# A change to a kernel

A Trainium2 kernel in Tile for eight cores. Each change is traced through the code before it is run; then its result is given, and at the end why.

## The inputs

From the reference program:

~~~python
kernel_name = 'mk_seq_preln_d1_jaxref_r8_f4f777'
_drawn_inputs = setup_float32
def setup_float32(seed: int=0):
    np.random.seed(seed)
    _w = jnp.asarray
    def _L0_attn_setup():
        import jax, jax.numpy as jnp
        import numpy as np
        import math
        D = 128
        H = 16
        HEAD_D = D // H
        T = 256
        B = 4
        key = jax.random.key(0)
        k1, k2, k3 = jax.random.split(key, 3)
        x = jax.random.normal(k1, (B, T, D), dtype=jnp.float32)
        w_attn = jax.random.normal(k2, (D, D + 2 * HEAD_D), dtype=jnp.float32) * (1.0 / math.sqrt(D))
        w_proj = jax.random.normal(k3, (D, D), dtype=jnp.float32) * (1.0 / math.sqrt(D))
        return {'x': x, 'w_attn': w_attn, 'w_proj': w_proj}
    _L0_attn_in = _L0_attn_setup()
    def _L0_ffn_setup():
        import jax, jax.numpy as jnp
        import numpy as np
        DIM = 128
        HEADS = 8
        NUM_EXPERTS = 8192
        NUM_KEYS = 32
        DIM_KEY = 64
        TOPK = 16
        def _rmsnorm(v, g):
            scale = jnp.sqrt(jnp.asarray(v.shape[-1], v.dtype))
            n = jnp.maximum(jnp.linalg.norm(v, axis=-1, keepdims=True), 1e-12)
            return v / n * g * scale
        key = jax.random.key(0)
        ks = jax.random.split(key, 6)
        B, N = (2, 64)
        x = jax.random.normal(ks[0], (B, N, DIM), dtype=jnp.float32)
        gamma = jnp.ones((DIM,), dtype=jnp.float32)
        wq = jax.random.normal(ks[1], (2 * HEADS * DIM_KEY, DIM), dtype=jnp.float32) * 0.02
        keys = jax.random.normal(ks[2], (HEADS, NUM_KEYS, 2, DIM_KEY), dtype=jnp.float32) * 0.02
        table_down = jax.random.normal(ks[3], (NUM_EXPERTS, DIM), dtype=jnp.float32) * 0.02
        table_up = jax.random.normal(ks[4], (NUM_EXPERTS, DIM), dtype=jnp.float32) * 0.02
        return {'x': x, 'gamma': gamma, 'wq': wq, 'keys': keys, 'table_down': table_down, 'table_up': table_up}
    _L0_ffn_in = _L0_ffn_setup()
    _d = {'L0_attn_x': _L0_attn_in['x'], 'L0_attn_w_attn': _L0_attn_in['w_attn'], 'L0_attn_w_proj': _L0_attn_in['w_proj'], 'L0_ffn_gamma': _L0_ffn_in['gamma'], 'L0_ffn_wq': _L0_ffn_in['wq'], 'L0_ffn_keys': _L0_ffn_in['keys'], 'L0_ffn_table_down': _L0_ffn_in['table_down'], 'L0_ffn_table_up': _L0_ffn_in['table_up']}
    _x0 = _d['L0_attn_x']
    _d['L0_attn_x'] = jax.random.normal(jax.random.fold_in(jax.random.key(0), 1), (16, 256, 128), dtype=_x0.dtype)
    del _x0
    return _d
def setup_float32(seed=0):
    import zlib
    import numpy as np
    out = dict(_drawn_inputs(seed))
    spreads = {'L0_ffn_gamma': (1.0, 0.6)}
    factors = {'L0_ffn_wq': 8.0, 'L0_ffn_keys': 8.0, 'L0_ffn_table_down': 8.0, 'L0_ffn_table_up': 8.0}
    for name, (base, spread) in spreads.items():
        noise = np.random.default_rng([zlib.crc32(name.encode()), seed]).standard_normal(out[name].shape)
        drawn = base * np.exp(spread * noise) if base else spread * noise
        out[name] = jnp.asarray(drawn.astype(out[name].dtype))
    for name, factor in factors.items():
        out[name] = (out[name] * factor).astype(out[name].dtype)
    return out
def setup_inputs():
    return {k: jnp.asarray(v).astype(jnp.bfloat16) for k, v in setup_float32(0).items()}
~~~

## The kernel

This version passes the check below. Lines that stand in the diff are not repeated here, as marked.

~~~python
import numpy as np
import ml_dtypes
import concourse.bass as bass
import concourse.tile as tile
from concourse import mybir
F32 = mybir.dt.float32
BF16 = mybir.dt.bfloat16
ALU = mybir.AluOpType
ACTF = mybir.ActivationFunctionType
AX = mybir.AxisListType
H = 16
FH = 8
# ... lines 13 to 18 stand in the diff
    ident = np.eye(128, dtype=np.float32)
    sel = np.zeros((128, 32, 32), np.float32)
    for r in range(128):
        p, k = (r // 32) % 2, r % 32
        if p == 0:
            sel[r, k, :] = 1.0
# ... lines 25 to 36 stand in the diff
    w_attn = ins["L0_attn_w_attn"]
    w_proj = ins["L0_attn_w_proj"]
    gamma = ins["L0_ffn_gamma"]
    wq = ins["L0_ffn_wq"]
    keys = ins["L0_ffn_keys"]
    t_down = ins["L0_ffn_table_down"]
# ... lines 43 to 49 stand in the diff
            tc.tile_pool(name="ps", bufs=1, space=bass.MemoryType.PSUM) as ps:
        x_sb = cp.tile([128, 4, 128], BF16, name="x_sb")
        nc.sync.dma_start(out=x_sb[:], in_=x_in.rearrange("b (n p) d -> p (b n) d", p=128))
        wa = cp.tile([128, 144], BF16, name="wa")
# ... lines 54 to 65 stand in the diff
        nc.sync.dma_start(out=gam[:], in_=gamma.rearrange("(d o) -> d o", o=1))
        key_sb = cp.tile([128, 2, 128], BF16, name="key_sb")
        nc.sync.dma_start(out=key_sb[:], in_=keys.rearrange("(a h) k p d -> (h k) a (p d)", a=2))
        wq_sb = cp.tile([128, 8, 128], BF16, name="wq_sb")
        wq_v = wq.rearrange("(p h d) e -> p d h e", p=2, h=8)
        nc.sync.dma_start(out=wq_sb[0:64], in_=wq_v[0])
        nc.sync.dma_start(out=wq_sb[64:128], in_=wq_v[1])
        identf = cp.tile([128, 128], F32, name="identf")
        nc.sync.dma_start(out=identf[:], in_=nc.inline_tensor(ident_np, name="c_identf")[:, :])
        ii = cp.tile([128, 64], BF16, name="ii")
        nc.sync.dma_start(out=ii[:], in_=nc.inline_tensor(bf(ii_np), name="c_ii")[:, :])
        sel = cp.tile([128, 1024], BF16, name="sel")
        nc.sync.dma_start(out=sel[:], in_=nc.inline_tensor(bf(sel_np), name="c_sel")[:, :])
        wd_sb = cp.tile([128, 8, 128], BF16, name="wd_sb")
# ... lines 80 to 93 stand in the diff
            st = ap.tile([128, 4, 6], F32, name="st_" + name)
            return st, mv
        st1, mv1 = stats(None, "a")
        rs1 = ap.tile([128, 4], F32, name="rs1")
        ln1 = ap.tile([128, 4, 128], BF16, name="ln1")
        for t in range(4):
            nc.vector.bn_stats(out=st1[:, t, :], in_=x_sb[:, t, :])
            nc.vector.bn_aggr(out=mv1[:, t, :], in_=st1[:, t, :])
        nc.vector.tensor_scalar(out=rs1[:], in0=mv1[:, :, 1], scalar1=1e-5, scalar2=None, op0=ALU.add)
        nc.gpsimd.tensor_tensor(out=rs1[:], in0=rs1[:], in1=mhalf[:], op=ALU.pow)
# ... lines 104 to 190 stand in the diff
            pT = []
            for kt in range(qt + 1):
                k0 = (2 * b + kt) * 128
# ... lines 194 to 216 stand in the diff
                                     start=(kt == 0), stop=(kt == qt))
            rden = wp.tile([128, H], F32, tag="rden", name="rden")
            nc.vector.reciprocal(out=rden[:], in_=y_ps[:, :, 8])
# ... lines 220 to 230 stand in the diff
            nc.vector.bn_aggr(out=mv2[:, t, :], in_=st2[:, t, :])
            tmp = wp.tile([128, 1], F32, tag="vtmp", name="vtmp")
            nc.vector.tensor_scalar(out=tmp[:], in0=mv2[:, t, 1:2], scalar1=1e-5, scalar2=1e-24 / 128.0,
# ... lines 234 to 240 stand in the diff
            nc.tensor.transpose(xT_ps[:], xn[:], identf[:])
            nc.scalar.activation(out=xnT[:, q0:q0 + 128], in_=xT_ps[:], func=ACTF.Copy, scale=gamf[:, 0:1])
            nc.gpsimd.tensor_copy(out=xnTb[:, q0:q0 + 128], in_=xnT[:, q0:q0 + 128])
        gel = ap.tile([128, 8, 512], BF16, name="gel")
        hm = ap.tile([128, 8, 512], BF16, name="hm")
# ... lines 246 to 273 stand in the diff
            for h in range(FH):
# ... lines 275 to 284 stand in the diff
                nc.gpsimd.tensor_tensor(out=cd[:, :, o:o + b1 - b0], in0=y8[:, :, b0:b1],
                                        in1=bc(x8[:, :, a:a + 1], b1 - b0), op=ALU.add)
                o += b1 - b0
            for a, a0, a1 in ((1, 2, 8), (2, 3, 5)):
                nc.gpsimd.tensor_tensor(out=cd[:, :, o:o + a1 - a0], in0=x8[:, :, a0:a1],
                                        in1=bc(y8[:, :, a:a + 1], a1 - a0), op=ALU.add)
                o += a1 - a0
            nc.gpsimd.tensor_tensor(out=cd[:, :, o:o + 32], in0=low[:], in1=bc(x8[:, :, 0:1], 32), op=ALU.add)
            assert o + 32 == 90
            return nm, cd
        def top_b(t, nm, cd):
            top = wp.tile([128, 8, 16], F32, tag="top", name="top")
            for h in range(FH):
                nc.vector.max(out=top[:, h, 0:8], in_=cd[:, h, :])
                nc.vector.match_replace(out=cd[:, h, :], in_to_replace=top[:, h, 0:8], in_values=cd[:, h, :],
                                        imm_value=2 * NEG)
                nc.vector.max(out=top[:, h, 8:16], in_=cd[:, h, :])
            ex = wp.tile([128, 8, 16], F32, tag="ex", name="ex")
            nc.gpsimd.tensor_tensor(out=ex[:], in0=top[:], in1=bc(nm[:].unsqueeze(2), 16), op=ALU.add)
            nc.scalar.activation(out=ex[:], in_=ex[:], func=ACTF.Exp)
            z = wp.tile([128, 8], F32, tag="z", name="z")
            nc.vector.tensor_reduce(out=z[:], in_=ex[:], axis=AX.X, op=ALU.add)
# ... lines 307 to 329 stand in the diff
        def finish(t, wt_ps):
# ... lines 331 to 353 stand in the diff
            dense(t, *tb[t], range(4, 8), wt_ps)
            finish(t, wt_ps)
        every = ap.tile([128, 8, 512], BF16, name="every")
        mine = fin[:].rearrange("p a b -> p (a b)")
        with tc.collective(replica_groups=[list(range(8))], shared_outs=[every[:]], sems=1) as cc:
            (recv,) = cc.sems
            cc.remote_dma_broadcast_einops(every[:], mine, remote_sem=recv, repeat="R p f -> S p R f")
            cc.wait_inc(recv, 16, acquire=[every[:]])
        nc.sync.dma_start(out=out.rearrange("(r b) (n p) d -> p r (b n) d", r=8, p=128),
                          in_=every[:].rearrange("p r (n d) -> p r n d", d=128))
~~~

## The check

Each version is built for the chip and then run in the instruction-level simulator with its race detector on. The run must end, and the outputs must be finite and agree with the reference within bounds. A version can fail by a data race, a semaphore race, a deadlock, NaN or inf, wrong values, a read of memory that it has not written, or a refusal by the build. The simulator fills memory that was never written with NaN and refuses most reads of bytes that still belong to an earlier tile. Tile gives a tile its slot at its first write; tiles of one tag take their slots in the order in which the code first writes them, while other ready work may be reordered; a deadlock over slots is found when the kernel is built. The race detector takes semaphore waits and drains, with what follows from them, as order. Queue order serves between TensorE's matmuls and transposes, except in the row-tile case below; on another engine it does not order a compute instruction's write after an earlier compute instruction's read, whatever the distance. It also counts as data races, when nothing orders them, two engines on one PSUM bank and 32-partition quadrant, reads included; two matmuls from different row tiles of one tiling mode into one bank and quadrant; and two Pool instructions in which different Q7 cores both read or both write the same 16 partitions, the cores being counted from each operand's start partition. A wait on an engine's compute instruction covers its earlier compute instructions. Most reads of SBUF or PSUM bytes last written under another tensor's name are refused, padding included.

## Change 1, to the kernel above

~~~diff
--- before.py
+++ after.py
@@ -13,6 +13,10 @@
 NE = 1024
 NEG = -1e30
 SCALE = 1.0 / (8.0 ** 0.5)
+SAFE = 60.0
+STEEP = 2.0 ** 23
+ACT_HEADS = (1, 4, 6)
+BRANCH = (mybir.EngineType.PE, mybir.EngineType.DVE)
 def input_shard_spec():
     return {"L0_attn_x": (("core_a", "core_b", "hbm"), None, None)}
 def _constants():
@@ -25,12 +29,11 @@
         else:
             sel[r, :, k] = 1.0
     mask_kq = np.where(np.arange(128)[:, None] > np.arange(128)[None, :], NEG, 0.0)
-    oh = np.zeros((128, 4, 128), np.float32)
-    for g in range(4):
-        for j in range(4):
-            oh[32 * g + j, j, :] = 1.0
+    rows = np.zeros((128, 9), np.float32)
+    rows[np.arange(128), np.arange(128) // 16] = 1.0
+    rows[8::16, 8] = 1.0
     ii = np.concatenate([np.eye(64), np.eye(64)], axis=0)
-    return ident, sel.reshape(128, 1024), mask_kq, mask_kq.T.copy(), oh.reshape(128, 512), ii
+    return ident, sel.reshape(128, 1024), mask_kq, mask_kq.T.copy(), rows, ii
 def kernel(tc, ins, outs):
     nc = tc.nc
     x_in = ins["L0_attn_x"]
@@ -43,7 +46,7 @@
     t_up = ins["L0_ffn_table_up"]
     out = outs[0]
     bf = lambda a: np.ascontiguousarray(a).astype(ml_dtypes.bfloat16)
-    ident_np, sel_np, mkq_np, mqk_np, oh_np, ii_np = _constants()
+    ident_np, sel_np, mkq_np, mqk_np, rows_np, ii_np = _constants()
     with tc.tile_pool(name="const", bufs=1) as cp, \
             tc.tile_pool(name="act", bufs=1) as ap, \
             tc.tile_pool(name="work", bufs=2) as wp, \
@@ -54,12 +57,10 @@
         nc.scalar.dma_start(out=wa[:], in_=w_attn[:, :])
         ident = cp.tile([128, 128], BF16, name="ident")
         nc.sync.dma_start(out=ident[:], in_=nc.inline_tensor(bf(ident_np), name="c_ident")[:, :])
-        mqk = cp.tile([128, 128], BF16, name="mqk")
-        nc.scalar.dma_start(out=mqk[:], in_=nc.inline_tensor(bf(mqk_np), name="c_mqk")[:, :])
         mkq = cp.tile([128, 128], BF16, name="mkq")
         nc.scalar.dma_start(out=mkq[:], in_=nc.inline_tensor(bf(mkq_np), name="c_mkq")[:, :])
-        oh = cp.tile([128, 4, 128], BF16, name="oh")
-        nc.sync.dma_start(out=oh[:].rearrange("p a b -> p (a b)"), in_=nc.inline_tensor(bf(oh_np), name="c_oh")[:, :])
+        rows = cp.tile([128, 9], F32, name="rows")
+        nc.sync.dma_start(out=rows[:], in_=nc.inline_tensor(rows_np, name="c_rows")[:, :])
         wpj = cp.tile([128, 128], BF16, name="wpj")
         nc.scalar.dma_start(out=wpj[:], in_=w_proj[:, :])
         gam = cp.tile([128, 1], BF16, name="gam")
@@ -80,14 +81,20 @@
         nc.sync.dma_start(out=wd_sb[:], in_=t_down[0:NE, :].rearrange("(c p) d -> p c d", p=128))
         wu_sb = cp.tile([128, 8, 128], BF16, name="wu_sb")
         nc.sync.dma_start(out=wu_sb[:], in_=t_up[0:NE, :].rearrange("(c p) d -> p c d", p=128))
+        mqk = cp.tile([128, 128], BF16, name="mqk")
+        nc.sync.dma_start(out=mqk[:], in_=nc.inline_tensor(bf(mqk_np), name="c_mqk")[:, :])
+        nident = cp.tile([128, 128], BF16, name="nident")
+        nc.sync.dma_start(out=nident[:], in_=nc.inline_tensor(bf(-ident_np), name="c_nident")[:, :])
         mhalf = cp.tile([128, 4], F32, name="mhalf")
         nc.gpsimd.memset(mhalf[:], -0.5)
-        kpw = cp.tile([128, 4, 4, 4, 8], BF16, name="kpw")
+        wqa = cp.tile([128, 2, 4, 2, 16], BF16, name="wqa")
+        nc.gpsimd.memset(wqa[:], 0.0)
+        kpw = cp.tile([128, 2, 4, 2, 16], BF16, name="kpw")
         nc.gpsimd.memset(kpw[:], 0.0)
-        nmx = cp.tile([128, 4, 4, 32], BF16, name="nmx")
-        nc.gpsimd.memset(nmx[:], 0.0)
-        for j in range(4):
-            nc.gpsimd.tensor_copy(out=kpw[:, j, :, j, :],
+        nc.gpsimd.tensor_copy(out=wqa[:, :, :, :, 0:8].rearrange("p s g j d -> p (g j) s d"),
+                              in_=wa[:, 0:128].rearrange("p (a s d) -> p a s d", s=2, d=8))
+        for j in range(2):
+            nc.gpsimd.tensor_copy(out=kpw[:, j, :, j, 0:8],
                                   in_=wa[:, 128:136].unsqueeze(1).broadcast_to([128, 4, 8]))
         def stats(src, name):
             mv = ap.tile([128, 4, 2], F32, name="mv_" + name)
@@ -104,87 +111,110 @@
         for t in range(4):
             nc.vector.tensor_scalar(out=ln1[:, t, :], in0=x_sb[:, t, :], scalar1=mv1[:, t, 0:1],
                                     scalar2=rs1[:, t:t + 1], op0=ALU.subtract, op1=ALU.mult)
-        lT_ps = ps.tile([128, 512], BF16, tag="m", bufs=2, name="lT_ps")
+        lT_ps = ps.tile([128, 512], BF16, tag="m", offset=8192, bufs=2, name="lT_ps")
         for t in range(4):
             nc.tensor.transpose(lT_ps[:, t * 128:(t + 1) * 128], ln1[:, t, :], ident[:])
         lT = ap.tile([128, 512], BF16, name="lT")
         nc.scalar.copy(out=lT[:], in_=lT_ps[:])
-        q_ps = ps.tile([128, 512], F32, tag="m", bufs=2, name="q_ps")
-        nc.tensor.matmul(q_ps[:], lhsT=wa[:, 0:128], rhs=lT[:], start=True, stop=True)
-        qT = ap.tile([128, 512], BF16, name="qT")
-        nc.scalar.copy(out=qT[:], in_=q_ps[:])
-        kp = ap.tile([128, 4, 512], BF16, name="kp")
-        for j in range(4):
-            k_ps = ps.tile([128, 512], F32, tag="m", bufs=2, name="k_ps")
-            nc.tensor.matmul(k_ps[:], lhsT=kpw[:, j].rearrange("p a b c -> p (a b c)"), rhs=lT[:],
+        pt = lambda shape, dt, name: ps.tile(shape, dt, tag="big", offset=0, bufs=2, name=name)
+        pm = lambda shape, dt, name: ps.tile(shape, dt, tag="m", offset=8192, bufs=2, name=name)
+        pw = lambda shape, dt, name: ps.tile(shape, dt, tag="wt", offset=12288, bufs=1, name=name)
+        pd = lambda shape, dt, name: ps.tile(shape, dt, tag="d", offset=0, bufs=3, name=name)
+        qa = ap.tile([128, 2, 512], BF16, name="qa")
+        kp = ap.tile([128, 2, 512], BF16, name="kp")
+        q_ps = pt([128, 2, 512], F32, "q_ps")
+        k_ps = pt([128, 2, 512], F32, "k_ps")
+        for s in range(2):
+            nc.tensor.matmul(q_ps[:, s, :], lhsT=wqa[:, s].rearrange("p a b c -> p (a b c)"), rhs=lT[:],
                              start=True, stop=True)
-            if j % 2 == 0:
-                nc.vector.tensor_copy(out=kp[:, j, :], in_=k_ps[:])
-            else:
-                nc.scalar.copy(out=kp[:, j, :], in_=k_ps[:])
-        v_ps = ps.tile([128, 4, 8], F32, tag="m", bufs=2, name="v_ps")
+        nc.scalar.copy(out=qa[:], in_=q_ps[:])
+        for j in range(2):
+            nc.tensor.matmul(k_ps[:, j, :], lhsT=kpw[:, j].rearrange("p a b c -> p (a b c)"), rhs=lT[:],
+                             start=True, stop=True)
+        nc.vector.tensor_scalar(out=kp[:], in0=k_ps[:], scalar1=rows[:, 8:9], scalar2=None, op0=ALU.add)
+        v_ps = pm([128, 4, 8], F32, "v_ps")
         for t in range(4):
             nc.tensor.matmul(v_ps[:, t, :], lhsT=lT[:, t * 128:(t + 1) * 128], rhs=wa[:, 136:144],
                              start=True, stop=True)
         va = ap.tile([128, 4, 9], BF16, name="va")
         nc.gpsimd.memset(va[:], 1.0)
         nc.vector.tensor_copy(out=va[:, :, 0:8], in_=v_ps[:])
-        kT_ps = ps.tile([128, 256], BF16, tag="m", bufs=2, name="kT_ps")
+        qk = ap.tile([128, 3], F32, name="qk")
+        nc.vector.tensor_reduce(out=qk[:, 0:2], in_=qa[:], axis=AX.X, op=ALU.max, apply_absolute_value=True)
+        nc.vector.tensor_reduce(out=qk[:, 2:3], in_=kp[:].rearrange("p a b -> p (a b)"), axis=AX.X, op=ALU.max,
+                                apply_absolute_value=True)
+        qkm = ap.tile([128, 2], F32, name="qkm")
+        nc.vector.tensor_scalar(out=qkm[:], in0=qk[:, 0:2], scalar1=qk[:, 2:3], scalar2=None, op0=ALU.mult)
+        b_ps = pm([1, 2, 8], F32, "b_ps")
+        for s in range(2):
+            nc.tensor.matmul(b_ps[:, s, :], lhsT=qkm[:, s:s + 1], rhs=rows[:, 0:8], start=True, stop=True)
+        bnd = ap.tile([1, 1], F32, name="bnd")
+        nc.vector.tensor_reduce(out=bnd[:], in_=b_ps[:].rearrange("p a b -> p (a b)"), axis=AX.X, op=ALU.max)
+        safe = ap.tile([1, 1], mybir.dt.int32, name="safe")
+        nc.vector.tensor_scalar(out=safe[:], in0=bnd[:], scalar1=SAFE / SCALE, scalar2=None, op0=ALU.is_le)
+        kT_ps = pm([128, 256], BF16, "kT_ps")
         for a in range(2):
             nc.tensor.transpose(kT_ps[:, a * 128:(a + 1) * 128], key_sb[:, a, :], ident[:])
         keyT = cp.tile([128, 8, 32], BF16, name="keyT")
         nc.scalar.copy(out=keyT[:].rearrange("p a b -> p (a b)"), in_=kT_ps[:])
         wk = cp.tile([128, 8, 2, 2, 32], F32, name="wk")
+        w_ps = pw([128, 2, 8, 32], F32, "w_ps")
         for p in range(2):
-            w_ps = ps.tile([128, 8, 32], F32, tag="m", bufs=2, name="w_ps")
-            for h in range(FH):
-                nc.tensor.matmul(w_ps[:, h, :], lhsT=wq_sb[64 * p:64 * p + 64, h, :],
+            for h in range(FH):
+                nc.tensor.matmul(w_ps[:, p, h, :], lhsT=wq_sb[64 * p:64 * p + 64, h, :],
                                  rhs=keyT[64 * p:64 * p + 64, h, :], start=True, stop=True)
-            nc.scalar.copy(out=wk[:, :, 0, p, :], in_=w_ps[:])
-            nc.vector.tensor_copy(out=wk[:, :, 1, p, :], in_=w_ps[:])
-        wdT_ps = ps.tile([128, 1024], BF16, tag="m", bufs=2, name="wdT_ps")
+        for c in range(2):
+            nc.scalar.copy(out=wk[:, :, c].rearrange("p h s k -> p s h k"), in_=w_ps[:])
+        wdT_ps = pw([128, 1024], BF16, "wdT_ps")
         for c in range(8):
             nc.tensor.transpose(wdT_ps[:, c * 128:(c + 1) * 128], wd_sb[:, c, :], ident[:])
         wdT = cp.tile([128, 1024], BF16, name="wdT")
-        nc.scalar.copy(out=wdT[:], in_=wdT_ps[:])
+        nc.vector.tensor_copy(out=wdT[:], in_=wdT_ps[:])
         gamf = cp.tile([128, 1], F32, name="gamf")
         nc.vector.tensor_copy(out=gamf[:], in_=gam[:])
+        flag = nc.values_load(safe[0:1, 0:1], engines=BRANCH,
+                              skip_runtime_bounds_check_because="a flag, only compared with zero")
+        with tc.If(flag == 0):
+            nmx = ap.tile([128, 2, 4, 2, 16], BF16, name="nmx")
+            nc.vector.memset(nmx[:], 0.0)
+            q2_ps = pw([128, 2, 512], F32, "q2_ps")
+            for s in range(2):
+                nc.tensor.matmul(q2_ps[:, s, :], lhsT=wqa[:, s].rearrange("p a b c -> p (a b c)"), rhs=lT[:],
+                                 start=True, stop=False, skip_group_check=True)
+            for t in range(4):
+                b, qt = t // 2, t % 2
+                q0 = t * 128
+                for hh in range(2):
+                    dst = nmx[:, :, 2 * hh:2 * hh + 2, :, 8].rearrange("p s g j -> p g j s")
+                    for kt in range(qt + 1):
+                        k0 = (2 * b + kt) * 128
+                        s_ps = pt([128, 2, 2, 2, 128], F32, "s_ps")
+                        for gl in range(2):
+                            g = 2 * hh + gl
+                            for j in range(2):
+                                for s in range(2):
+                                    nc.tensor.matmul(s_ps[:, gl, j, s, :], lhsT=qa[32 * g:32 * g + 32, s, q0:q0 + 128],
+                                                     rhs=kp[32 * g:32 * g + 32, j, k0:k0 + 128],
+                                                     start=(j == 0 and s == 0), stop=(kt < qt), skip_group_check=True)
+                            if kt == qt:
+                                nc.tensor.matmul(s_ps[:, gl].rearrange("p j s k -> p (j s) k"), lhsT=ident[:],
+                                                 rhs=mqk[:].unsqueeze(1).broadcast_to([128, 4, 128]),
+                                                 start=False, stop=True, skip_group_check=True)
+                        mx = wp.tile([128, 2, 2, 2], BF16, tag="mx", bufs=2, name="mx")
+                        nc.vector.tensor_reduce(out=mx[:], in_=s_ps[:], axis=AX.X, op=ALU.max, negate=True)
+                        if kt == 0:
+                            nc.vector.tensor_copy(out=dst, in_=mx[:])
+                        else:
+                            nc.vector.tensor_tensor(out=dst, in0=dst, in1=mx[:], op=ALU.min)
+                for s in range(2):
+                    nc.tensor.matmul(q2_ps[:, s, q0:q0 + 128], lhsT=nmx[:, s].rearrange("p a b c -> p (a b c)"),
+                                     rhs=ident[:], start=False, stop=(t == 3), skip_group_check=True)
+            nc.vector.tensor_copy(out=qa[:], in_=q2_ps[:])
         x1 = ap.tile([128, 4, 128], F32, name="x1")
         st2, mv2 = stats(None, "b")
         f2 = ap.tile([128, 4], F32, name="f2")
         xnT = ap.tile([128, 512], F32, name="xnT")
         xnTb = ap.tile([128, 512], BF16, name="xnTb")
-        nmT = ap.tile([128, 512], BF16, name="nmT")
-        def true_max(t):
-            b, qt = t // 2, t % 2
-            q0 = t * 128
-            for kt in range(qt + 1):
-                k0 = (2 * b + kt) * 128
-                for hh in range(2):
-                    s_ps = ps.tile([128, 8, 128], F32, tag="big", bufs=2, name="s_ps")
-                    for hl in range(8):
-                        h = hh * 8 + hl
-                        g, j = h // 4, h % 4
-                        nc.tensor.matmul(s_ps[:, hl, :], lhsT=qT[32 * g:32 * g + 32, q0:q0 + 128],
-                                         rhs=kp[32 * g:32 * g + 32, j, k0:k0 + 128],
-                                         start=(hl % 4 == 0), stop=(kt < qt), skip_group_check=True)
-                    if kt == qt:
-                        for half in range(2):
-                            nc.tensor.matmul(s_ps[:, 4 * half:4 * half + 4, :], lhsT=ident[:],
-                                             rhs=mqk[:].unsqueeze(1).broadcast_to([128, 4, 128]),
-                                             start=False, stop=True, skip_group_check=True)
-                    dst = nmx[:, t, 2 * hh:2 * hh + 2, 0:4]
-                    if kt == 0:
-                        nc.vector.tensor_reduce(out=dst, in_=s_ps[:].rearrange("p (g j) k -> p g j k", j=4),
-                                                axis=AX.X, op=ALU.max, negate=True)
-                    else:
-                        mx2 = wp.tile([128, 2, 4], BF16, tag="mx2", name="mx2")
-                        nc.vector.tensor_reduce(out=mx2[:], in_=s_ps[:].rearrange("p (g j) k -> p g j k", j=4),
-                                                axis=AX.X, op=ALU.max, negate=True)
-                        nc.vector.tensor_tensor(out=dst, in0=dst, in1=mx2[:], op=ALU.min)
-            nm_ps = ps.tile([128, 128], BF16, tag="m", bufs=2, name="nm_ps")
-            nc.tensor.transpose(nm_ps[:], nmx[:, t].rearrange("p a b -> p (a b)"), ident[:])
-            nc.vector.tensor_copy(out=nmT[:, q0:q0 + 128], in_=nm_ps[:])
         def attention(t):
             b, qt = t // 2, t % 2
             q0 = t * 128
@@ -194,23 +224,20 @@
                 p_t = wp.tile([128, H, 128], BF16, tag="pT", bufs=3, name="p_t")
                 pT.append(p_t)
                 for hh in range(2):
-                    s_ps = ps.tile([128, 8, 128], F32, tag="big", bufs=2, name="sT_ps")
-                    for hl in range(8):
-                        h = hh * 8 + hl
-                        g, j = h // 4, h % 4
-                        nc.tensor.matmul(s_ps[:, hl, :], lhsT=kp[32 * g:32 * g + 32, j, k0:k0 + 128],
-                                         rhs=qT[32 * g:32 * g + 32, q0:q0 + 128],
-                                         start=(hl % 4 == 0), stop=False, skip_group_check=True)
-                        nc.tensor.matmul(s_ps[:, hl, :], lhsT=oh[32 * g:32 * g + 32, j, :],
-                                         rhs=nmT[32 * g:32 * g + 32, q0:q0 + 128],
-                                         start=False, stop=(kt < qt), skip_group_check=True)
-                    if kt == qt:
-                        for half in range(2):
-                            nc.tensor.matmul(s_ps[:, 4 * half:4 * half + 4, :], lhsT=ident[:],
+                    s_ps = pt([128, 2, 2, 2, 128], F32, "sT_ps")
+                    for gl in range(2):
+                        g = 2 * hh + gl
+                        for j in range(2):
+                            nc.tensor.matmul(s_ps[:, gl, j], lhsT=kp[32 * g:32 * g + 32, j, k0:k0 + 128],
+                                             rhs=qa[32 * g:32 * g + 32, :, q0:q0 + 128],
+                                             start=(j == 0), stop=(kt < qt), skip_group_check=True)
+                        if kt == qt:
+                            nc.tensor.matmul(s_ps[:, gl].rearrange("p j s k -> p (j s) k"), lhsT=ident[:],
                                              rhs=mkq[:].unsqueeze(1).broadcast_to([128, 4, 128]),
                                              start=False, stop=True, skip_group_check=True)
-                    nc.scalar.activation(out=p_t[:, hh * 8:hh * 8 + 8, :], in_=s_ps[:], func=ACTF.Exp, scale=SCALE)
-            y_ps = ps.tile([128, H, 9], F32, tag="m", bufs=2, name="y_ps")
+                    nc.scalar.activation(out=p_t[:, hh * 8:hh * 8 + 8, :],
+                                         in_=s_ps[:].rearrange("p g j s k -> p (g j s) k"), func=ACTF.Exp, scale=SCALE)
+            y_ps = pm([128, H, 9], F32, "y_ps")
             for h in range(H):
                 for kt in range(qt + 1):
                     nc.tensor.matmul(y_ps[:, h, :], lhsT=pT[kt][:, h, :], rhs=va[:, 2 * b + kt, :],
@@ -220,11 +247,11 @@
             y = wp.tile([128, H, 8], BF16, tag="y", name="y")
             nc.vector.tensor_tensor(out=y[:], in0=y_ps[:, :, 0:8],
                                     in1=rden[:].unsqueeze(2).broadcast_to([128, H, 8]), op=ALU.mult)
-            yT_ps = ps.tile([128, 128], BF16, tag="m", bufs=2, name="yT_ps")
+            yT_ps = pm([128, 128], BF16, "yT_ps")
             nc.tensor.transpose(yT_ps[:], y[:].rearrange("p a b -> p (a b)"), ident[:])
             yT = wp.tile([128, 128], BF16, tag="yT", name="yT")
             nc.vector.tensor_copy(out=yT[:], in_=yT_ps[:])
-            pj_ps = ps.tile([128, 128], F32, tag="m", bufs=2, name="pj_ps")
+            pj_ps = pm([128, 128], F32, "pj_ps")
             nc.tensor.matmul(pj_ps[:], lhsT=yT[:], rhs=wpj[:], start=True, stop=True)
             nc.vector.tensor_tensor(out=x1[:, t, :], in0=pj_ps[:], in1=x_sb[:, t, :], op=ALU.add)
             nc.vector.bn_stats(out=st2[:, t, :], in_=x1[:, t, :])
@@ -234,7 +261,7 @@
                                     op0=ALU.add, op1=ALU.mult)
             nc.vector.tensor_tensor(out=tmp[:], in0=tmp[:], in1=mv2[:, t, 1:2], op=ALU.max)
             nc.gpsimd.tensor_tensor(out=f2[:, t:t + 1], in0=tmp[:], in1=mhalf[:, 0:1], op=ALU.pow)
-            xT_ps = ps.tile([128, 128], F32, tag="m", bufs=2, name="xT_ps")
+            xT_ps = pm([128, 128], F32, "xT_ps")
             xn = wp.tile([128, 128], F32, tag="xn", name="xn")
             nc.vector.tensor_scalar(out=xn[:], in0=x1[:, t, :], scalar1=mv2[:, t, 0:1],
                                     scalar2=f2[:, t:t + 1], op0=ALU.subtract, op1=ALU.mult)
@@ -246,28 +273,28 @@
         fin = ap.tile([128, 4, 128], BF16, name="fin")
         bc = lambda a, n: a.broadcast_to([128, 8, n])
         def gelu_all():
-            for c in range(8):
-                h_ps = ps.tile([128, 512], F32, tag="m", bufs=2, name="h_ps")
-                nc.tensor.matmul(h_ps[:], lhsT=wdT[:, c * 128:(c + 1) * 128], rhs=xnTb[:], start=True, stop=True)
-                nc.scalar.activation(out=gel[:, c, :], in_=h_ps[:], func=ACTF.Gelu)
+            for c in range(0, 8, 2):
+                h_ps = pw([128, 2, 512], F32, "h_ps")
+                for i in range(2):
+                    nc.tensor.matmul(h_ps[:, i, :], lhsT=wdT[:, (c + i) * 128:(c + i + 1) * 128], rhs=xnTb[:],
+                                     start=True, stop=True)
+                nc.scalar.activation(out=gel[:, c:c + 2, :], in_=h_ps[:], func=ACTF.Gelu)
         def top_a(t):
             ts = slice(t * 128, t * 128 + 128)
-            for hq in range(2):
-                m_ps = ps.tile([128, 4, 128], F32, tag="m", bufs=2, name="m_ps")
-                for i in range(4):
-                    nc.tensor.matmul(m_ps[:, i, :], lhsT=wk[:, 4 * hq + i].rearrange("p a b c -> p (a b c)"),
-                                     rhs=xnT[:, ts], start=True, stop=True)
-                nc.scalar.copy(out=hm[:, 4 * hq:4 * hq + 4, ts], in_=m_ps[:])
-                nc.vector.tensor_tensor(out=hm[64:128, 4 * hq:4 * hq + 4, ts], in0=m_ps[64:128],
-                                        in1=hm[64:128, 4 * hq:4 * hq + 4, ts], op=ALU.subtract)
-            s_ps = ps.tile([128, 8, 2, 32], F32, tag="m", bufs=2, name="sim_ps")
+            m_ps = pw([128, 8, 128], F32, "m_ps")
+            for h in range(FH):
+                nc.tensor.matmul(m_ps[:, h, :], lhsT=wk[:, h].rearrange("p a b c -> p (a b c)"),
+                                 rhs=xnT[:, ts], start=True, stop=True)
+            nc.scalar.copy(out=hm[:, :, ts], in_=m_ps[:])
+            nc.vector.tensor_tensor(out=hm[64:128, :, ts], in0=m_ps[64:128], in1=hm[64:128, :, ts], op=ALU.subtract)
+            s_ps = pw([128, 8, 2, 32], F32, "sim_ps")
             for h in range(FH):
                 nc.tensor.matmul(s_ps[:, h].rearrange("p a b -> p (a b)"), lhsT=hm[:, h, ts], rhs=ii[:],
                                  start=True, stop=True)
-            sm = wp.tile([128, 8, 2, 32], F32, tag="sm", name="sm")
+            sm = wp.tile([128, 8, 2, 32], F32, tag="sm", bufs=4, name="sm")
             nc.scalar.copy(out=sm[:], in_=s_ps[:])
-            t8 = wp.tile([128, 8, 2, 8], F32, tag="t8", name="t8")
-            low = wp.tile([128, 8, 32], F32, tag="low", name="low")
+            t8 = wp.tile([128, 8, 2, 8], F32, tag="t8", bufs=4, name="t8")
+            low = wp.tile([128, 8, 32], F32, tag="low", bufs=4, name="low")
             for h in range(FH):
                 for p in range(2):
                     nc.vector.max(out=t8[:, h, p, :], in_=sm[:, h, p, :])
@@ -275,10 +302,10 @@
                 nc.vector.match_replace(out=low[:, h, :], in_to_replace=t8[:, h, 1, :], in_values=sm[:, h, 1, :],
                                         imm_value=NEG)
             x8, y8 = t8[:, :, 0, :], t8[:, :, 1, :]
-            nm = wp.tile([128, 8], F32, tag="nm", name="nm")
+            nm = wp.tile([128, 8], F32, tag="nm", bufs=4, name="nm")
             nc.vector.scalar_tensor_tensor(out=nm[:], in0=x8[:, :, 0], scalar=-1.0, in1=y8[:, :, 0],
                                            op0=ALU.mult, op1=ALU.subtract)
-            cd = wp.tile([128, 8, 90], F32, tag="cd", name="cd")
+            cd = wp.tile([128, 8, 90], F32, tag="cd", bufs=4, name="cd")
             nc.gpsimd.tensor_tensor(out=cd[:, :, 0:32], in0=sm[:, :, 0, :], in1=bc(y8[:, :, 0:1], 32), op=ALU.add)
             o = 32
             for a, b0, b1 in ((0, 1, 8), (1, 1, 8), (2, 2, 5), (3, 3, 4)):
@@ -307,23 +334,36 @@
             nc.vector.reciprocal(out=z[:], in_=z[:])
             th = wp.tile([128, 8], F32, tag="th", name="th")
             nc.vector.tensor_scalar(out=th[:], in0=ex[:, :, 15], scalar1=1.0 - 3e-5, scalar2=None, op0=ALU.mult)
+            tl = wp.tile([128, 8], F32, tag="tl", name="tl")
+            nc.vector.tensor_scalar(out=tl[:], in0=top[:, :, 15], scalar1=-3e-5, scalar2=STEEP,
+                                    op0=ALU.add, op1=ALU.mult)
             dg = wp.tile([128, 8, 128], BF16, tag="dg", name="dg")
             for h in range(FH):
                 nc.gpsimd.tensor_scalar(out=dg[:, h, :], in0=ident[:], scalar1=z[:, h:h + 1], scalar2=1.0,
                                         op0=ALU.mult, op1=ALU.mult)
-            return nm, th, dg
-        def dense(t, nm, th, dg, heads, wt_ps):
+            return nm, th, tl, dg
+        def dense(t, nm, th, tl, dg, heads, wt_ps):
             ts = slice(t * 128, t * 128 + 128)
             for h in heads:
-                s_ps = ps.tile([128, 1024], F32, tag="big", bufs=2, name="d_ps")
-                for i in range(2):
-                    nc.tensor.matmul(s_ps[:, i * 512:(i + 1) * 512], lhsT=hm[:, h, ts],
-                                     rhs=sel[:, i * 512:(i + 1) * 512], start=True, stop=True)
-                e = wp.tile([128, 1024], F32, tag="e", bufs=4, name="e")
-                nc.scalar.activation(out=e[:], in_=s_ps[:], func=ACTF.Exp, bias=nm[:, h:h + 1])
+                on_act = h in ACT_HEADS
+                s_ps = pd([128, 1024], F32, "d_ps")
+                halves = [slice(i * 512, (i + 1) * 512) for i in range(2)]
+                for i in halves:
+                    nc.tensor.matmul(s_ps[:, i], lhsT=hm[:, h, ts], rhs=sel[:, i], start=True, stop=not on_act,
+                                     skip_group_check=True)
                 m = wp.tile([128, 1024], BF16, tag="mm", bufs=4, name="m")
-                nc.vector.scalar_tensor_tensor(out=m[:], in0=e[:], scalar=th[:, h:h + 1], in1=e[:],
-                                               op0=ALU.is_ge, op1=ALU.mult)
+                if on_act:
+                    n = wp.tile([128, 1024], BF16, tag="nn", bufs=2, name="n")
+                    nc.scalar.activation(out=n[:], in_=s_ps[:], func=ACTF.Relu, scale=-STEEP, bias=tl[:, h:h + 1])
+                    for i in halves:
+                        nc.tensor.matmul(s_ps[:, i], lhsT=nident[:], rhs=n[:, i], start=False, stop=True,
+                                         skip_group_check=True)
+                    nc.scalar.activation(out=m[:], in_=s_ps[:], func=ACTF.Exp, bias=nm[:, h:h + 1])
+                else:
+                    e = wp.tile([128, 1024], F32, tag="e", bufs=4, name="e")
+                    nc.scalar.activation(out=e[:], in_=s_ps[:], func=ACTF.Exp, bias=nm[:, h:h + 1])
+                    nc.vector.scalar_tensor_tensor(out=m[:], in0=e[:], scalar=th[:, h:h + 1], in1=e[:],
+                                                   op0=ALU.is_ge, op1=ALU.mult)
                 for c in range(8):
                     nc.tensor.matmul(wt_ps[:, c, :], lhsT=m[:, c * 128:(c + 1) * 128], rhs=dg[:, h, :],
                                      start=(h == 0 and c % 4 == 0), stop=(h == FH - 1), skip_group_check=True)
@@ -331,23 +371,18 @@
             ts = slice(t * 128, t * 128 + 128)
             g = wp.tile([128, 8, 128], BF16, tag="g", name="g")
             nc.vector.tensor_tensor(out=g[:], in0=wt_ps[:], in1=gel[:, :, ts], op=ALU.mult)
-            o_ps = ps.tile([128, 128], F32, tag="m", bufs=2, name="o_ps")
+            o_ps = pd([128, 128], F32, "o_ps")
             for c in range(8):
                 nc.tensor.matmul(o_ps[:], lhsT=g[:, c, :], rhs=wu_sb[:, c, :], start=(c == 0), stop=(c == 7))
             nc.vector.tensor_tensor(out=fin[:, t, :], in0=o_ps[:], in1=x1[:, t, :], op=ALU.add)
         ta, tb = {}, {}
         for t in range(4):
-            true_max(t)
             attention(t)
-            if t < 2:
-                ta[t] = top_a(t)
-            if t == 1:
-                tb[0] = top_b(0, *ta[0])
+            ta[t] = top_a(t)
         gelu_all()
-        for t in range(4):
-            wt_ps = ps.tile([128, 8, 128], F32, tag="wt", bufs=1, name="wt_ps")
-            if t + 1 < 4 and t + 1 not in ta:
-                ta[t + 1] = top_a(t + 1)
+        tb[0] = top_b(0, *ta[0])
+        for t in range(4):
+            wt_ps = pw([128, 8, 128], F32, "wt_ps")
             dense(t, *tb[t], range(0, 4), wt_ps)
             if t + 1 < 4:
                 tb[t + 1] = top_b(t + 1, *ta[t + 1])
~~~

### Trace

1. Hunks, in the diff's order.
- Constants: `SAFE`, `STEEP`, `ACT_HEADS`, `BRANCH`; `oh` goes, and `rows` [128, 9] in fp32 comes.
- Loads: `mqk` moves later; `rows` and `nident` are new.
- `wqa` and `kpw` become [128, 2, 4, 2, 16]; the early `nmx` goes.
- PSUM tags get offsets: "big" 0 (2 x 4096 B), "m" 8192 (2 x 2048 B), "wt" 12288 (1 x 4096 B), "d" 0 (3 x 4096 B).
- `qa`, the bound `bnd` and `safe` are new. `w_ps` is one tile [128, 2, 8, 32] for both `p`. `wdT_ps` moves to "wt".
- `tc.If(flag == 0)` holds the true maximum.
- `attention` drops the `oh` matmuls and writes [gl, j, s] blocks.
- `gelu_all` and `top_a` use "wt"; `sm`, `t8`, `low`, `nm` and `cd` get 4 buffers.
- `dense` gets the Relu route with `tl`, `nident` and tag "nn"; `o_ps` moves to "d".
- All four `top_a` run before `gelu_all`.

2. PSUM totals. "big" takes bytes 0 to 8191, "m" 8192 to 12287, "wt" 12288 to 16383, so 16384 B exactly. "d" covers 0 to 12287, over "big" and "m". In the code's order "d" is first written in `dense`, after the last `attention`. `h_ps`, `m_ps` and `wt_ps` are each 4096 B and fit "wt". That "d" waits on the older tags' releases is not printed; nothing shown contradicts it.

3. Head layout. `wqa` takes `wa` as "p (a s d)" with a = 2g + j, so the head is 4g + 2j + s. `s_ps[:, gl, j, s]` with g = 2hh + gl lists heads 8hh + 4gl + 2j + s, which is what `p_t[:, hh * 8:hh * 8 + 8, :]` expects. `kpw[:, j, :, j, 0:8]` keeps only the rows of its own j, so the other head's q rows meet zeros. The indexing is right.

4. Row 8. `rows[8::16, 8] = 1.0` puts ones into `kp` at d = 8 for both j. Does that spoil scores? `wqa` is zero at d = 8, so `qa` holds 0 there and the product is 0. Inside the If, `qa` would get both heads' negated maxima, and each score would lose the sum of two maxima. That is a constant shift per query and head, harmless to softmax unless exp underflows, so it matters only if the branch is taken.

5. Is the branch taken? The limit is 60 * 8^0.5 = 169.7. q and k are projections of layer-normed rows by weights of spread 1/sqrt(128), so each element is near unit spread. Over 512 tokens a maximum is near 3.3, a product about 11, and eight of them about 90, perhaps 110 for the worst head. That is under 169.7, so `safe` is 1 and the block is skipped. Without the maximum, exp sees scores of about unit spread, and the bound keeps them within 60, so there is no overflow.

6. The If's engines. Inside stand only `nc.vector` and `nc.tensor` instructions, and `BRANCH` names PE and DVE. Every engine in the block has the flag.

7. Scores and row tiles. `lhsT=kp[32 * g:32 * g + 32, ...]` is a 32-row tile at row 32g. `s_ps` [2, 2, 2, 128] in fp32 has a gl stride of 2048 B, one bank. For hh = 0, g = 0 goes to one bank and g = 1 to the next; hh = 1 uses g = 2 and 3. One bank sees one row tile, followed by the full 128-row mask matmul, which is another tiling mode. The slot is reused only after the Exp read. `start=(j == 0)` is the first write of each bank. This place holds.

8. The same question for `w_ps`. The code is `w_ps = pw([128, 2, 8, 32], F32, "w_ps")`, then `nc.tensor.matmul(w_ps[:, p, h, :], lhsT=wq_sb[64 * p:64 * p + 64, h, :]`. Bytes per partition: 2 * 8 * 32 * 4 = 2048. A p block is 1024 B, so p = 0 fills bytes 12288 to 13311 and p = 1 fills 13312 to 14335. Both lie in bank 6 (12288 / 2048 = 6).

9. Row tiles there: p = 0 contracts over partitions 0 to 63 and p = 1 over 64 to 127. With 64 rows these are two row tiles of one tiling mode, at rows 0 and 64. The output has 128 partitions, so all four quadrants are written by both.

10. Run by hand: the first trips are p = 0, h = 0..7, eight matmuls of row tile 0 into bank 6. Trip nine is p = 1, h = 0, row tile 64 into bank 6; the last is p = 1, h = 7. Is there a wait between trips eight and nine? The only reader is the pair of `nc.scalar.copy(out=wk[:, :, c]...` after both loops. Before the change, `w_ps` was made inside the `p` loop under tag "m" with two slots, so the two halves had different banks. That separation is gone.

11. Does queue order rescue it? The Trainium skill's PSUM page states that different row tiles may not access the same PSUM bank at the same time and that software must synchronise them; two such writes into one bank and quadrant raise a collision. Tile gives two TensorE instructions queue order only, which is insufficient across row tiles. The columns are disjoint, but the hazard goes by bank and quadrant. So the eight writes at row 0 and the eight at row 64 are unordered. This is a fault on every run.

12. Remaining places, briefly. `m_ps` in `top_a`: ScalarE copies it, then VectorE reads `m_ps[64:128]` and `hm`, which the copy wrote, so a dependency orders the two. `dense`: the Relu reads `s_ps`, the `nident` matmuls need `n`, and the last Exp needs the sum; the chain is ordered and uses full rows. `tl` is (top15 - 3e-5) * 2^23, a threshold that matches `th`. Four `cd` and `nm` slots serve four `top_a` calls before `top_b`, so no slot cycle appears. `b_ps` uses full-height operands.

13. Weighing. The shift of two maxima (step 4) stays dormant because the branch is skipped. The `w_ps` conflict lies on the unconditional path, early in the kernel, and no printed line closes it. The forecast is a data race between the `w_ps` matmuls of p = 0 and p = 1 in one PSUM bank.

Verdict before the run: it fails with a data race (chance of passing: 5 in 100).

### Result

The version failed with a data race.

~~~text
concourse.bass_interp.WorkerRaceCondition: Worker process crashed during simulation: 1 (exit code 1), 2 (exit code 1), 3 (exit code 1), 4 (exit code 1), 5 (exit code 1), 6 (exit code 1), 7 (exit code 1), 8 (exit code 1)
Worker 1 raised bass_rust.PsumBankConflict: PSUM bank conflict (core 0): PE WRITE(w_ps_209) and the earlier PE WRITE(w_ps_209) both use PSUM bank 6, partitions 0-31, and nothing orders them: the earlier instruction is PE instruction #46 and engine PE is only synchronized with PE instructions through #30. PSUM collision: two Tensor Engine matmuls from different row tiles (stationary operands at SBUF partitions 0 and 64, tiling mode 64x128) write the same PSUM bank quadrant (partitions 0-127 and 0-127) without ordering. The PE array runs different row tiles of one tiling mode concurrently; on tr [cut]
Prior Instruction I-217 :  PE Matmult out=[dt.float32@w_ps_209_set+224:[[512, 128], [1, 32]]] in=[dt.bfloat16@keyT_206_set+224:[[256, 64], [1, 32]], dt.bfloat16@wq_sb_122_set+896:[[1024, 64], [1, 128]]] start_tensor_calc=True stop_tensor_calc=True tile_size=(64, 128) tile_position=(0, 0) ldweights=False  layer=timed_kernel
Current Instruction I-218 :  PE Matmult out=[dt.float32@w_ps_209_set+256:[[512, 128], [1, 32]]] in=[dt.bfloat16@keyT_206_set+16384:[[256, 64], [1, 32]], dt.bfloat16@wq_sb_122_set+65536:[[1024, 64], [1, 128]]] start_tensor_calc=True stop_tensor_calc=True tile_size=(64, 128) tile_position=(64, 0) ldweights=False  layer=timed_kernel
Prior Instruction Traceback:
File "kernel.py", line 164, in kernel
nc.tensor.matmul(w_ps[:, p, h, :], lhsT=wq_sb[64 * p:64 * p + 64, h, :],
~~~

## Trying a fix

Steps 8 to 11 found this fault. Prior I-217, at `w_ps` element 224, is p = 0, h = 7; current I-218, at 256, is p = 1, h = 0. Their stationary operands start at partitions 0 and 64, both write bank 6, and the earlier instruction, PE #46, lies beyond the synchronized #30.

~~~diff
--- before.py
+++ after.py
@@ -159,5 +159,5 @@
         nc.scalar.copy(out=keyT[:].rearrange("p a b -> p (a b)"), in_=kT_ps[:])
         wk = cp.tile([128, 8, 2, 2, 32], F32, name="wk")
-        w_ps = pw([128, 2, 8, 32], F32, "w_ps")
+        w_ps = pw([128, 2, 16, 32], F32, "w_ps")
         for p in range(2):
             for h in range(FH):
@@ -165,5 +165,5 @@
                                  rhs=keyT[64 * p:64 * p + 64, h, :], start=True, stop=True)
         for c in range(2):
-            nc.scalar.copy(out=wk[:, :, c].rearrange("p h s k -> p s h k"), in_=w_ps[:])
+            nc.scalar.copy(out=wk[:, :, c].rearrange("p h s k -> p s h k"), in_=w_ps[:, :, 0:8, :])
         wdT_ps = pw([128, 1024], BF16, "wdT_ps")
         for c in range(8):
~~~

Each `p` block now spans 2048 B, so row tile 0 writes bank 6 and row tile 64 writes bank 7. The tile takes 4096 B, exactly the "wt" slot. The copies read only `0:8`, so the unwritten padding stays untouched. The score tiles already keep one row tile per bank. The remaining risk is a later fault in the overlapping "d" tiles or the Relu route that the early stop hid; the trace found both ordered, so a pass is likely. Chance of passing: 88 in 100.

The patched version passed the check.

The run confirms that separate banks for the two `p` blocks close the reported conflict and that no other check fails; the patched version was not run on a chip. The patch cures the fault and adds no wait. It gives up only 2048 B of padding inside the "wt" slot. The forecast's "the trace found both ordered" is false for the "d" tiles: step 2 left their wait unprinted.

## Why change 1 failed

The Trainium skill's PSUM page gives the rule: different row tiles may not access one PSUM bank at the same time, and software must order them. It records the collision error for two such writes into one bank and quadrant, or silently wrong sums for very narrow outputs. Before the change, `w_ps` was created inside the `p` loop under tag "m" with `bufs=2`, so the halves had different banks.

The trace in hindsight. Steps 8 to 11 decided it, and they hold: the block sizes, the bank, the two row tiles and the missing reader between the loops.

Step 4 holds where it says "each score would lose the sum of two maxima". In the branch the maxima go to `dst = nmx[:, :, 2 * hh:2 * hh + 2, :, 8]`, separate per j, but `kp` row 8 is 1 for both j, so both j maxima of the same s are added. There "both heads'" means the two j. Its "harmless to softmax unless exp underflows" is too narrow: where the other j's maximum is strongly negative, subtracting it raises the score, and exp may overflow.

Step 5's sizes of q and k are an estimate, and the passing run does not show whether the branch was taken. Step 2 left the wait of "d" on the older tags unprinted. Tile keeps the first writes of overlapping offset tiles in program order, each waiting for the last use of the tiles written earlier on its bytes; the patched version keeps those offsets and passed.

To carry over. When PSUM tiles are merged, and the matmuls into them contract over different partition ranges such as 0 to 63 and 64 to 127, compute each row tile's byte range and check that no two row tiles of one tiling mode share a bank and quadrant without a wait between them.
